# A change to a kernel

A Trainium2 kernel in raw Bass. Each change is traced through the code before it is run; then its result is given, and at the end why.

## The inputs

From the reference program:

~~~python
kernel_name = 'mk_xattn_ffn_d1_seqx_r4_3cdfb0'
~~~

The reference program's inputs, by name, type and shape:

~~~text
x: float32 [128, 128, 256]
ctx_1024: float32 [128, 128, 256]
L0_xattn_Wq: float32 [256, 256]
L0_xattn_bq: float32 [256]
L0_xattn_Wk: float32 [256, 256]
L0_xattn_bk: float32 [256]
L0_xattn_Wv: float32 [256, 256]
L0_xattn_bv: float32 [256]
L0_xattn_Wo: float32 [256, 256]
L0_xattn_bo: float32 [256]
L0_ffn_W1: float32 [256, 128]
L0_ffn_b1: float32 [128]
L0_ffn_W2: float32 [128, 8]
L0_ffn_b2: float32 [8]
L0_ffn_expert_W: float32 [8, 256, 256]
L0_ffn_expert_b: float32 [8, 256]
~~~

## The kernel

This version passes the check below. Parts that the changes do not touch are left out, as marked.

~~~python
import concourse.bass as bass
from concourse import mybir
from contextlib import ExitStack
F32 = mybir.dt.float32
F32R = mybir.dt.float32r
BF16 = mybir.dt.bfloat16
U32 = mybir.dt.uint32
I32 = mybir.dt.int32
ALU = mybir.AluOpType
ACT = mybir.ActivationFunctionType
def build(nc, x, ctx, wq, bq, wk, bk, wv, bv, wo, bo, w1, b1, w2, b2, we, be, out):
    TILES, P, D = x.shape
    KC = D // P
    E = we.shape[0]
    FF = w1.shape[1]
    C = 32
    NCH = P // C
    PAIRS = D // C
    HD = C // 2
    EPS = 1e-5
    TOKENS = TILES * P
    CAP = TOKENS + P
    SPARE = E * CAP
    ROW = D + 4
    MEAN, RSTD, TOKEN = D, D + 2, D + 3
    NOBODY = 1 << 20
    SLOTS = TILES + E
    STAGES = 5
    RING = 8
    WEIGHTS = 16 * 12
    EXPERTS = 16 * (E + 1)
    POOL_MADE = 18
    MADE = 7
    FILL_STEPS = E + 4 + 3 * (E - 1) + 4
    with ExitStack() as stack:
        def sb(name, shape, dt=F32):
            return stack.enter_context(nc.sbuf_tensor(name, shape, dt))
        def bank(name):
            return stack.enter_context(nc.psum_tensor(name, [P, 512], F32))
        def sem(name):
            return stack.enter_context(nc.semaphore(name))
        buckets = nc.dram_tensor("buckets", (SPARE + P, ROW), F32, kind="Internal").ap()
        ident = sb("ident", [P, P])
        tri = sb("tri", [P, P])
        before = sb("before", [P, P], BF16)
        ones = sb("ones", [P, P], BF16)
        chunk_mask = sb("chunk_mask", [P, 2 * PAIRS, C])
        head_sel = sb("head_sel", [P, 2])
        neg_half = sb("neg_half", [P, 1])
# ... lines 50 to 57 left out
        bias_qkv = sb("bias_qkv", [P, 3 * D])
        bias_o = sb("bias_o", [P, D])
# ... lines 60 to 73 left out
        w1_sb = sb("w1_sb", [P, KC, FF])
        w2_sb = sb("w2_sb", [FF, E])
        x_in = sb("x_in", [P, 2, D])
        ctx_in = sb("ctx_in", [P, 2, D])
        st1 = sb("st1", [P, 6])
        mv1 = sb("mv1", [P, 2])
# ... lines 80 to 84 left out
        qk = sb("qk", [P, 2 * D])
# ... lines 86 to 104 left out
        xb = sb("xb", [P, 2, D])
        row = sb("row", [P, 2, ROW])
        st2 = sb("st2", [P, 6])
        ve2 = sb("ve2", [P, 1])
        x2n = sb("x2n", [P, D])
        x2_f = sb("x2_f", [P, D])
# ... lines 111 to 124 left out
        one_e = sb("one_e", [1, E])
        jump = sb("jump", [1, E])
        step_row = sb("step_row", [1, SLOTS])
        slot_e = sb("slot_e", [1, SLOTS])
        slot_row = sb("slot_row", [1, SLOTS])
        slot_used = sb("slot_used", [1, SLOTS])
        expert_of = sb("expert_of", [1, SLOTS], I32)
        row_of = sb("row_of", [1, SLOTS], I32)
        rows2 = sb("rows2", [P, RING, ROW])
        x3n = sb("x3n", [P, 2, D])
        x3_hi = sb("x3_hi", [P, 2, D], F32R)
        x3_lo = sb("x3_lo", [P, 2, D], F32R)
        sums = sb("sums", [P, RING, D])
        token = sb("token", [P, RING], U32)
        b_xc = bank("b_xc")
        b_qk = bank("b_qk")
        b_v = bank("b_v")
        b_sc = bank("b_sc")
        b_st = bank("b_st")
        b_y = bank("b_y")
        b_z = bank("b_z")
        b_o = bank("b_o")
# ... lines 147 to 153 left out
        s_x = [sem("s_x0"), sem("s_x1")]
# ... lines 155 to 159 left out
        s_mv1 = sem("s_mv1")
# ... lines 161 to 163 left out
        s_xb = sem("s_xb")
# ... lines 165 to 167 left out
        s_qk = sem("s_qk")
        s_v = sem("s_v")
        s_qkb = sem("s_qkb")
        s_vb = sem("s_vb")
# ... lines 172 to 184 left out
        s_o = sem("s_o")
# ... lines 186 to 193 left out
        s_x1s = sem("s_x1s")
# ... lines 195 to 197 left out
        s_rstd2 = sem("s_rstd2")
        s_token = sem("s_token")
        s_x2n = sem("s_x2n")
        s_x2T = sem("s_x2T")
        s_x2f = sem("s_x2f")
        s_hid = sem("s_hid")
# ... lines 204 to 214 left out
        s_outs = [sem(f"s_outs{r}") for r in range(RING)]
        s_x3n = sem("s_x3n")
        s_x3T = sem("s_x3T")
        s_x3h = sem("s_x3h")
        s_x3l = sem("s_x3l")
        s_prod = sem("s_prod")
        s_sums = sem("s_sums")
        s_tok2 = sem("s_tok2")
        block = stack.enter_context(nc.Block())
        def n(t, per=1, k=0):
            i, d = t
            return 2 * per * i + per * d + k
        def half(t):
            i, d = t
            return i + d // 2
        def slot(t):
            return t[1] % 2
        def schedule(eng, step):
            def one(i, u, live):
                step(*((i, u - k) if live(k) else None for k in range(STAGES)))
            lead = STAGES + STAGES % 2
            for j in range(lead):
                one(j // 2, j % 2, lambda k: j - k >= 0)
            with eng.Fori(lead // 2, TILES // 2, 1) as i:
                for u in range(2):
                    one(i, u, lambda k: True)
            for j in range(TILES, TILES + STAGES - 1):
                one(j // 2, j % 2, lambda k: j - k < TILES)
        def tile_no(t):
            return 2 * t[0] + t[1] if isinstance(t[0], int) else TILES
        def of(dram, t):
            return dram.rearrange("(i u) p n -> i u p n", u=2)[bass.ds(half(t), 1), slot(t), :, :]\
                .rearrange("o p n -> (o p) n")
        def m(t, per=1, k=0):
            i, d = t
            return RING * per * i + per * d + k
        def turn(t):
            i, d = t
            return i + d // RING
        def slot_schedule(eng, step, begin=lambda first, how_many: None):
            begin((0, 0), RING - 2)
            for j in range(RING):
                step(*((0, j - k) if j - k >= 0 else None for k in range(3)))
            with eng.Fori(1, SLOTS // RING, 1) as i:
                begin((i, -2), RING)
                for u in range(RING):
                    step(*((i, u - k) for k in range(3)))
            begin((SLOTS // RING, -2), 2)
            for j in range(SLOTS, SLOTS + 2):
                step(*((j // RING, j % RING - k) if j - k < SLOTS else None for k in range(3)))
        def slot_no_of(t):
            return RING * t[0] + t[1] if isinstance(t[0], int) else SLOTS
        @block.sync
        def _(sp):
            for k, w in enumerate((wq, wk, wv, wo)):
                sp.dma_start(stage_small[:, :, k * D:(k + 1) * D],
                             w.rearrange("(k p) n -> p k n", p=P)).then_inc(s_wld, 16)
            sp.dma_start(w1_sb[:, :, :], w1.rearrange("(k p) n -> p k n", p=P)).then_inc(s_wld, 16)
            sp.dma_start(w2_sb[:, :], w2).then_inc(s_wld, 16)
            for k, b in enumerate((bq, bk, bv)):
                sp.dma_start(bias_qkv[:, k * D:(k + 1) * D],
                             b.rearrange("(o n) -> o n", o=1).to_broadcast((P, D))).then_inc(s_wld, 16)
            sp.dma_start(bias_o[:, :], bo.rearrange("(o n) -> o n", o=1).to_broadcast((P, D))).then_inc(s_wld, 16)
            sp.dma_start(bias_1[:, :], b1.rearrange("(n o) -> n o", o=1)).then_inc(s_wld, 16)
            sp.dma_start(bias_2[:, :], b2.rearrange("(o n) -> o n", o=1).to_broadcast((P, E))).then_inc(s_wld, 16)
            def load_experts():
                for e in range(E):
                    sp.dma_start(stage_w[:, :, e, :], we[e, :, :].rearrange("(k p) n -> p k n", p=P)).then_inc(s_eld, 16)
                sp.dma_start(stage_be[:, :, :], be.rearrange("(o e) n -> o e n", o=1)).then_inc(s_eld, 16)
                sp.wait_ge(s_const, POOL_MADE)
                sp.dma_start(buckets[SPARE:SPARE + P, :], pad_row[:, :]).then_inc(s_spare, 16)
            def step(norm, project, attend, merge, route):
                if norm:
                    if tile_no(norm) >= 2:
                        sp.wait_ge(s_xb, n(norm, k=-1))
                        sp.wait_ge(s_xn, n(norm, k=-1))
                    sp.dma_start(x_in[:, slot(norm), :], of(x, norm)).then_inc(s_x[slot(norm)], 16)
                    if tile_no(norm) >= 2:
                        sp.wait_ge(s_t1, n(norm, k=-1))
                    sp.dma_start(ctx_in[:, slot(norm), :], of(ctx, norm)).then_inc(s_ctx[slot(norm)], 16)
                    if tile_no(norm) == 1:
                        load_experts()
            schedule(sp, step)
            for s in range(2):
                sp.wait_ge(s_bucket[s], 16 * (TILES // 2))
            sp.wait_ge(s_pad, 16 * E)
            sp.wait_ge(s_spare, 16)
            sp.wait_ge(s_fill, FILL_STEPS)
            def slot_step(load, transpose, multiply):
                if load:
                    r = load[1] % RING
                    first_row = sp.value_load(row_of[0:1, bass.ds(m(load), 1)], min_val=0, max_val=SPARE)
                    if slot_no_of(load) >= RING:
                        sp.wait_ge(s_outs[r], 16 * turn(load))
                    sp.dma_start(rows2[:, r, :], buckets[bass.ds(first_row, P), :]).then_inc(s_rows2[r], 16)
            slot_schedule(sp, slot_step)
        @block.gpsimd
        def _(pool):
            pool.memset(ident[:, :], 0.0).then_inc(s_const, 1)
            pool.memset(tri[:, :], 1.0).then_inc(s_const, 1)
            pool.memset(before[:, :], 1.0).then_inc(s_const, 1)
            pool.memset(ones[:, :], 1.0).then_inc(s_const, 1)
# ... lines 317 to 334 left out
                               base=0, pattern=[[1, P]], channel_multiplier=-1).then_inc(s_const, 1)
            pool.affine_select(out=before[:, :], in_=before[:, :], compare_op=ALU.is_gt, fill=0.0,
                               base=0, pattern=[[1, P]], channel_multiplier=-1).then_inc(s_const, 1)
            pool.memset(pad_row[:, TOKEN:TOKEN + 1].bitcast(U32), NOBODY).then_inc(s_const, 1)
            pool.wait_ge(s_wld, WEIGHTS)
            def step(norm, project, attend, merge, route):
                if norm:
                    pool.wait_ge(s_mv1, n(norm, k=1))
                    pool.tensor_tensor(ve1[:, :], mv1[:, 1:2], eps_col[:, :], ALU.add).then_inc(s_ve1, 1)
                    pool.wait_ge(s_ve1, n(norm, k=1))
                    pool.tensor_tensor(rstd1[:, :], ve1[:, :], neg_half[:, :], ALU.pow).then_inc(s_rstd1, 1)
                if merge:
                    pool.wait_ge(s_res, n(merge, k=1))
                    pool.wait_ge(s_rz, n(merge, k=1))
                    pool.tensor_tensor(att[:, :], res[:, :], rz[:, :], ALU.mult).then_inc(s_att, 1)
                if attend:
                    pool.wait_ge(s_zinv, n(attend, k=1))
                    pool.tensor_tensor(z_prod[:, :], z[:, :], z_inv[:, :], ALU.mult).then_inc(s_zprod, 1)
                if project:
                    if tile_no(project) >= 2:
                        pool.wait_ge(s_x1s, n(project, k=-1))
                    pool.wait_ge(s_x[slot(project)], 16 * half(project) + 16)
                    pool.tensor_tensor(xb[:, slot(project), :], x_in[:, slot(project), :], bias_o[:, :],
                                       ALU.add).then_inc(s_xb, 1)
                if merge:
                    pool.wait_ge(s_mv2, n(merge, k=1))
                    pool.tensor_tensor(ve2[:, :], row[:, slot(merge), MEAN + 1:MEAN + 2], eps_col[:, :],
                                       ALU.add).then_inc(s_ve2, 1)
                    pool.wait_ge(s_ve2, n(merge, k=1))
                    pool.tensor_tensor(row[:, slot(merge), RSTD:RSTD + 1], ve2[:, :], neg_half[:, :],
                                       ALU.pow).then_inc(s_rstd2, 1)
                    pool.tensor_copy(row[:, slot(merge), TOKEN:TOKEN + 1].bitcast(U32),
                                     tokens[:, bass.ds(n(merge), 1)]).then_inc(s_token, 1)
                if route:
                    pool.wait_ge(s_place, n(route, k=1))
                    pool.wait_ge(s_token, n(route, k=1))
                    pool.tensor_tensor(onehots[:, :], onehots[:, :], onehot[:, :], ALU.add).then_inc(s_hots, 1)
                    pool.indirect_dma_start(buckets, bass.IndirectOffsetOnAxis(place[:, slot(route):slot(route) + 1], 0),
                                            row[:, slot(route), :], None).then_inc(s_bucket[slot(route)], 16)
            schedule(pool, step)
            pool.wait_ge(s_count, 3)
            for e in range(E):
                pool.indirect_dma_start(buckets, bass.IndirectOffsetOnAxis(pad_place[:, e:e + 1], 0),
                                        pad_row[:, :], None).then_inc(s_pad, 16)
            def slot_step(load, transpose, multiply):
                if multiply:
                    pool.wait_ge(s_sums, m(multiply, k=1))
                    pool.wait_ge(s_tok2, m(multiply, k=1))
                if load:
                    r = load[1] % RING
                    pool.wait_ge(s_rows2[r], 16 * turn(load) + 16)
                    pool.tensor_tensor(token[:, r:r + 1], rows2[:, r, TOKEN:TOKEN + 1].bitcast(U32), zero_u[:, :],
                                       ALU.add).then_inc(s_tok2, 1)
                if multiply:
                    r = multiply[1] % RING
                    pool.indirect_dma_start(out.rearrange("t p n -> (t p) n"),
                                            bass.IndirectOffsetOnAxis(token[:, r:r + 1], 0), sums[:, r, :], None,
                                            bounds_check=TOKENS - 1, oob_is_err=False).then_inc(s_outs[r], 16)
            slot_schedule(pool, slot_step)
            for r in range(RING):
                pool.wait_ge(s_outs[r], 16 * (SLOTS // RING))
        @block.scalar
        def _(act):
# ... lines 398 to 404 left out
            def step(norm, project, attend, merge, route):
                if attend:
                    if tile_no(attend) >= 1:
                        act.wait_ge(s_rz, n(attend))
                    act.wait_ge(s_z, n(attend, k=1))
                    act.activation(z[:, :], b_z[:, 0:D], ACT.Copy).then_inc(s_zc, 1)
                    act.activation(z_ln[:, :], b_z[:, 0:D], ACT.Ln).then_inc(s_zc, 1)
                    act.wait_ge(s_zc, n(attend, 2, 2))
                    act.activation(z_inv[:, :], z_ln[:, :], ACT.Exp, scale=-1.0).then_inc(s_zinv, 1)
                if project:
                    act.wait_ge(s_qkb, n(project, k=1))
                    act.activation(qk_exp[:, :], qk[:, :], ACT.Exp).then_inc(s_exp, 1)
                if route:
                    act.wait_ge(s_x2T, n(route, k=1))
                    act.activation(x2_f[:, :], b_z[:, 0:D], ACT.Copy).then_inc(s_x2f, 1)
                if attend:
                    act.wait_ge(s_states, n(attend, k=1))
                    act.activation(state[C:2 * C, :, :], b_st[C:2 * C, 0:D].rearrange("p (a b) -> p a b", b=C),
                                   ACT.Copy).then_inc(s_state, 1)
                    act.activation(state[2 * C:P, :, :], b_st[2 * C:P, 0:D].rearrange("p (a b) -> p a b", b=C),
                                   ACT.Copy).then_inc(s_state, 1)
                if project:
                    act.activation(qk_pos[:, :], qk[:, :], ACT.Relu).then_inc(s_exp, 1)
                if route:
                    act.wait_ge(s_hid, n(route, k=1))
                    act.activation(hT[:, :], b_y[0:FF, 0:P], ACT.Relu, bias=bias_1[:, :]).then_inc(s_hT, 1)
                if norm:
                    act.wait_ge(s_t1, n(norm, k=1))
                    act.activation(xc_hi[:, :], b_xc[:, :], ACT.Copy).then_inc(s_xch, 1)
                if norm and tile_no(norm) == 2:
                    act.wait_ge(s_eld, EXPERTS)
                    act.activation(be_hi[:, :, :], stage_be[:, :, :], ACT.Copy).then_inc(s_ehi, 1)
                if norm and 2 <= tile_no(norm) < 2 + KC:
                    piece = tile_no(norm) - 2
                    act.activation(we_hi[:, piece, :, :], stage_w[:, piece, :, :], ACT.Copy).then_inc(s_ehi, 1)
                if merge:
                    act.wait_ge(s_attT, n(merge, k=1))
                    act.activation(attT_hi[:, :], b_sc[:, 0:D], ACT.Copy).then_inc(s_ath, 1)
                if project:
                    act.wait_ge(s_qkT, n(project, k=1))
                    for h in range(2):
                        act.activation(qsel[:, slot(project), :, h, :], qkT[:, 0, :, :], ACT.Copy,
                                       scale=head_sel[:, h:h + 1]).then_inc(s_qsel, 1)
                if attend:
                    act.wait_ge(s_o, n(attend, k=1))
                    act.activation(res0[:, :, :],
                                   b_o[:, :].rearrange("p (a h b) -> p a h b", h=2, b=C)[:, :, 0, :],
                                   ACT.Copy, scale=head_sel[:, 0:1]).then_inc(s_res0, 1)
            schedule(act, step)
            def slot_step(load, transpose, multiply):
                if transpose:
                    act.wait_ge(s_x3T, m(transpose, k=1))
                    act.activation(x3_hi[:, transpose[1] % 2, :], (b_xc, b_sc)[transpose[1] % 2][:, 0:D],
                                   ACT.Copy).then_inc(s_x3h, 1)
            slot_schedule(act, slot_step)
        @block.vector
        def _(dve):
# ... lines 462 to 465 left out
            for c in range(NCH):
                dve.memset(head_sel[C * c:C * c + HD, 0:1], 1.0)
                last = dve.memset(head_sel[C * c:C * c + HD, 1:2], 0.0)
            last.then_inc(s_cst, 1)
            dve.wait_ge(s_const, POOL_MADE)
            for c in range(NCH):
                for h in range(2 * PAIRS):
                    last = dve.tensor_copy(chunk_mask[C * c:C * c + C, h, :], tri[C * c:C * c + C, C * c:C * c + C])
            last.then_inc(s_cst, 1)
            dve.wait_ge(s_hi, 3)
            dve.tensor_tensor(wqkv_lo[:, :, :], stage_small[:, :, 0:3 * D], wqkv_hi[:, :, :].bitcast(F32),
                              ALU.subtract).then_inc(s_cst, 1)
            dve.tensor_tensor(wo_lo[:, :, :], stage_small[:, :, 3 * D:4 * D], wo_hi[:, :, :].bitcast(F32),
                              ALU.subtract).then_inc(s_cst, 1)
            dve.wait_ge(s_cst, MADE)
            def step(norm, project, attend, merge, route):
                if norm:
                    dve.wait_ge(s_x[slot(norm)], 16 * half(norm) + 16)
                    dve.bn_stats(st1[:, :], x_in[:, slot(norm), :]).then_inc(s_st1, 1)
                    dve.wait_ge(s_st1, n(norm, k=1))
                if route:
                    dve.wait_ge(s_rstd2, n(route, k=1))
                    dve.tensor_scalar(x2n[:, :], row[:, slot(route), 0:D], row[:, slot(route), MEAN:MEAN + 1],
                                      row[:, slot(route), RSTD:RSTD + 1], ALU.subtract, ALU.mult).then_inc(s_x2n, 1)
                if norm:
                    dve.bn_aggr(mv1[:, :], st1[:, :]).then_inc(s_mv1, 1)
                if project:
                    dve.wait_ge(s_qk, n(project, k=1))
                    dve.tensor_tensor(qk[:, :], b_qk[:, :], bias_qkv[:, 0:2 * D], ALU.add).then_inc(s_qkb, 1)
                if project:
                    dve.wait_ge(s_v, n(project, k=1))
                    dve.tensor_tensor(v[:, slot(project), :], b_v[:, 0:D], bias_qkv[:, 2 * D:3 * D],
                                      ALU.add).then_inc(s_vb, 1)
                if norm:
                    dve.wait_ge(s_rstd1, n(norm, k=1))
                    if tile_no(norm) >= 1:
                        dve.wait_ge(s_t1, n(norm))
                    dve.tensor_scalar(xn[:, :], x_in[:, slot(norm), :], mv1[:, 0:1], rstd1[:, 0:1],
                                      ALU.subtract, ALU.mult).then_inc(s_xn, 1)
                if attend:
                    dve.wait_ge(s_sc, n(attend, k=1))
                    dve.tensor_tensor(scores[:, :, :, :].rearrange("p a h b -> p (a h b)"), b_sc[:, :],
                                      chunk_mask[:, :, :].rearrange("p a b -> p (a b)"), ALU.mult).then_inc(s_scores, 1)
                if project:
                    dve.wait_ge(s_exp, n(project, 2, 2))
                    dve.scalar_tensor_tensor(qkp[:, :], qk_exp[:, :], 1.0, qk_pos[:, :], ALU.min, ALU.add).then_inc(s_qkp, 1)
                if route:
                    dve.wait_ge(s_lgp, n(route, k=1))
                    dve.tensor_tensor(logits[:, :], b_z[:, 0:E], bias_2[:, :], ALU.add).then_inc(s_pick, 1)
                    dve.wait_ge(s_pick, n(route, 3, 1))
                if merge:
                    dve.wait_ge(s_ath, n(merge, k=1))
                    dve.tensor_tensor(attT_lo[:, :], b_sc[:, 0:D], attT_hi[:, :].bitcast(F32), ALU.subtract).then_inc(s_atl, 1)
                if route:
                    dve.max(top[:, :], logits[:, :]).then_inc(s_pick, 1)
# ... lines 521 to 526 left out
                if norm:
                    dve.wait_ge(s_xch, n(norm, k=1))
                    dve.tensor_tensor(xc_lo[:, :], b_xc[:, :], xc_hi[:, :].bitcast(F32), ALU.subtract).then_inc(s_xcl, 1)
                if route:
                    if tile_no(route) >= 1:
# ... lines 532 to 534 left out
                if norm and tile_no(norm) == 3:
                    dve.wait_ge(s_ehi, 1)
                    dve.tensor_tensor(be_lo[:, :, :], stage_be[:, :, :], be_hi[:, :, :].bitcast(F32),
                                      ALU.subtract).then_inc(s_elo, 1)
                if norm and 3 <= tile_no(norm) < 3 + KC:
                    piece = tile_no(norm) - 3
                    dve.wait_ge(s_ehi, 2 + piece)
                    dve.tensor_tensor(we_lo[:, piece, :, :], stage_w[:, piece, :, :], we_hi[:, piece, :, :].bitcast(F32),
                                      ALU.subtract).then_inc(s_elo, 1)
                if merge:
                    dve.wait_ge(s_y, n(merge, k=1))
                    dve.wait_ge(s_xb, n(merge, k=1))
                    if tile_no(merge) >= 2:
                        dve.wait_ge(s_bucket[slot(merge)], 16 * half(merge))
                    dve.tensor_tensor(row[:, slot(merge), 0:D], b_y[:, 0:D], xb[:, slot(merge), :], ALU.add).then_inc(s_x1s, 1)
                    dve.wait_ge(s_x1s, n(merge, k=1))
                    dve.bn_stats(st2[:, :], row[:, slot(merge), 0:D]).then_inc(s_st2, 1)
                    dve.wait_ge(s_st2, n(merge, k=1))
                if attend:
                    dve.wait_ge(s_res0, n(attend, k=1))
                    dve.scalar_tensor_tensor(resT[:, :, :],
                                             b_o[:, :].rearrange("p (a h b) -> p a h b", h=2, b=C)[:, :, 1, :],
                                             head_sel[:, 1:2], res0[:, :, :], ALU.mult, ALU.add).then_inc(s_resT, 1)
                if merge:
                    dve.bn_aggr(row[:, slot(merge), MEAN:MEAN + 2], st2[:, :]).then_inc(s_mv2, 1)
                if attend:
                    dve.wait_ge(s_zprod, n(attend, k=1))
# ... lines 562 to 565 left out
                if route:
# ... lines 567 to 570 left out
                    dve.tensor_scalar(place[:, slot(route):slot(route) + 1], pick[:, 0:1], float(CAP), rank[:, 0:1],
                                      ALU.mult, ALU.add).then_inc(s_place, 1)
            schedule(dve, step)
            done = [0]
            def chain(ins):
                done[0] += 1
                ins.then_inc(s_fill, 1)
                dve.wait_ge(s_fill, done[0])
            dve.wait_ge(s_count, 1)
            dve.tensor_copy(count[:, :], b_v[:, 0:E]).then_inc(s_count, 1)
            dve.wait_ge(s_count, 2)
            dve.tensor_tensor(pad_place[:, :], count[:, :], pad_at[:, :], ALU.add).then_inc(s_count, 1)
            for e in range(E):
                chain(dve.tensor_scalar(over[:, :], multiples[:, :], count[0:1, e:e + 1], None, ALU.is_lt, ALU.add,
# ... lines 585 to 587 left out
            chain(dve.tensor_scalar(slot_row[:, :], slot_no[:, :], float(P), None, ALU.mult))
            chain(dve.memset(slot_e[:, :], 0.0))
            for e in range(E - 1):
                chain(dve.tensor_scalar(step_row[:, :], slot_no[:, :], fill_sum[:, e:e + 1], jump[:, e:e + 1],
                                        ALU.is_ge, ALU.mult))
                chain(dve.tensor_tensor(slot_row[:, :], slot_row[:, :], step_row[:, :], ALU.add))
                chain(dve.scalar_tensor_tensor(slot_e[:, :], slot_no[:, :], fill_sum[:, e:e + 1], slot_e[:, :],
                                               ALU.is_ge, ALU.add))
            chain(dve.tensor_scalar(slot_used[:, :], slot_no[:, :], fill_sum[:, E - 1:E], None, ALU.is_lt))
            chain(dve.scalar_tensor_tensor(slot_row[:, :], slot_row[:, :], float(SPARE), slot_used[:, :],
                                           ALU.subtract, ALU.mult))
            chain(dve.tensor_scalar(row_of[:, :], slot_row[:, :], float(SPARE), None, ALU.add))
            chain(dve.tensor_copy(expert_of[:, :], slot_e[:, :]))
            assert done[0] == FILL_STEPS
            def slot_step(load, transpose, multiply):
                if transpose:
                    dve.wait_ge(s_x3h, m(transpose, k=1))
                    dve.tensor_tensor(x3_lo[:, transpose[1] % 2, :], (b_xc, b_sc)[transpose[1] % 2][:, 0:D],
                                      x3_hi[:, transpose[1] % 2, :].bitcast(F32), ALU.subtract).then_inc(s_x3l, 1)
                if load:
                    r = load[1] % RING
                    dve.wait_ge(s_rows2[r], 16 * turn(load) + 16)
                    if slot_no_of(load) >= 2:
                        dve.wait_ge(s_x3T, m(load, k=-1))
                    dve.tensor_scalar(x3n[:, load[1] % 2, :], rows2[:, r, 0:D], rows2[:, r, MEAN:MEAN + 1],
                                      rows2[:, r, RSTD:RSTD + 1], ALU.subtract, ALU.mult).then_inc(s_x3n, 1)
                if multiply:
                    r = multiply[1] % RING
                    dve.wait_ge(s_prod, m(multiply, k=1))
                    if slot_no_of(multiply) >= RING:
                        dve.wait_ge(s_outs[r], 16 * turn(multiply))
                    dve.tensor_tensor(sums[:, r, :], (b_qk, b_v)[multiply[1] % 2][:, 0:D], rows2[:, r, 0:D],
                                      ALU.add).then_inc(s_sums, 1)
            slot_schedule(dve, slot_step)
        @block.tensor
        def _(pe):
# ... lines 624 to 626 left out
            def split_product(dst, lhs_hi, lhs_lo, rhs_hi, rhs_lo, last_of_group=True):
                parts = [(k, a, b) for k in range(KC) for a, b in
                         ((lhs_hi, rhs_hi), (lhs_hi, rhs_lo), (lhs_lo, rhs_hi))]
                for i, (k, a, b) in enumerate(parts):
                    last = pe.matmul(dst, a(k), b(k), start=(i == 0), stop=(last_of_group and i == len(parts) - 1))
                return last
            def rows(c):
                return slice(C * c, C * c + C)
            def step(norm, project, attend, merge, route):
                a = slot(attend) if attend else 0
                def score(pairs):
                    for p in pairs:
                        for c in range(NCH):
                            last = pe.matmul(b_sc[rows(c), 2 * C * p:2 * C * (p + 1)], qkT[rows(c), 1, p, :],
                                             qsel[rows(c), a, p, :, :], start=True, stop=True)
                    return last
                def attention(pairs):
                    for p in pairs:
                        for c in range(NCH):
                            last = pe.matmul(b_o[rows(c), 2 * C * p:2 * C * (p + 1)], v[rows(c), a, C * p:C * p + C],
                                             scores[rows(c), p, :, :], start=True, stop=(c == 0))
                        for c in range(1, NCH):
                            last = pe.matmul(b_o[rows(c), 2 * C * p:2 * C * (p + 1)], state[rows(c), p, :],
                                             qsel[rows(c), a, p, :, :], start=False, stop=True)
                    return last
                def project_to(dst, of_ctx, first):
                    at = D * of_ctx
                    return split_product(dst, lambda k: xc_hi[:, at + k * P:at + (k + 1) * P],
                                         lambda k: xc_lo[:, at + k * P:at + (k + 1) * P],
                                         lambda k: wqkv_hi[:, k, first:first + D], lambda k: wqkv_lo[:, k, first:first + D])
                if attend:
                    pe.wait_ge(s_qkp, n(attend, k=1))
                    if tile_no(attend) >= 3:
                        pe.wait_ge(s_pick, n(attend, 3, -8))
                    pe.matmul(b_z[:, 0:D], tri[:, :], qkp[:, 0:D], start=True, stop=True).then_inc(s_z, 1)
                if attend:
                    pe.wait_ge(s_qkT, n(attend, k=1))
                    pe.wait_ge(s_qsel, n(attend, 2, 2))
                if project:
                    pe.wait_ge(s_xcl, n(project, k=1))
                    if tile_no(project) >= 1:
                        pe.wait_ge(s_qkb, n(project))
                    project_to(b_qk[:, 0:D], 0, 0)
                if attend:
                    score(range(0, PAIRS // 2))
                if project:
                    project_to(b_qk[:, D:2 * D], 1, D).then_inc(s_qk, 1)
                if project:
                    if tile_no(project) >= 4:
                        pe.wait_ge(s_rank, n(project, k=-3))
                    project_to(b_v[:, 0:D], 1, 2 * D).then_inc(s_v, 1)
                if attend:
                    pe.wait_ge(s_vb, n(attend, k=1))
                    for p in range(PAIRS):
                        for c in range(NCH - 1, 0, -1):
                            last = pe.matmul(b_st[rows(c), C * p:C * p + C], qkp[0:C * c, D + C * p:D + C * p + C],
                                             v[0:C * c, a, C * p:C * p + C], start=True, stop=True)
                    last.then_inc(s_states, 1)
                if route:
                    pe.wait_ge(s_x2n, n(route, k=1))
                    if attend:
                        pe.wait_ge(s_zc, n(attend, 2, 2))
                    for k in range(KC):
                        last = pe.transpose(b_z[:, k * P:(k + 1) * P], x2n[:, k * P:(k + 1) * P], ident[:, :])
                    last.then_inc(s_x2T, 1)
                if attend:
                    score(range(PAIRS // 2, PAIRS)).then_inc(s_sc, 1)
                if route:
                    pe.wait_ge(s_x2f, n(route, k=1))
                    for k in range(KC):
                        last = pe.matmul(b_y[0:FF, 0:P], w1_sb[:, k, :], x2_f[:, k * P:(k + 1) * P],
                                         start=(k == 0), stop=(k == KC - 1))
                    last.then_inc(s_hid, 1)
                if norm:
                    pe.wait_ge(s_xn, n(norm, k=1))
                    pe.wait_ge(s_ctx[slot(norm)], 16 * half(norm) + 16)
                    for k in range(KC):
                        pe.transpose(b_xc[:, k * P:(k + 1) * P], xn[:, k * P:(k + 1) * P], ident[:, :])
                    for k in range(KC):
                        last = pe.transpose(b_xc[:, D + k * P:D + (k + 1) * P],
                                            ctx_in[:, slot(norm), k * P:(k + 1) * P], ident[:, :])
                    last.then_inc(s_t1, 1)
                if attend:
                    pe.wait_ge(s_state, n(attend, 2, 2))
                    if tile_no(attend) >= 1:
                        pe.wait_ge(s_resT, n(attend))
                    pe.wait_ge(s_scores, n(attend, k=1))
                if merge:
                    pe.wait_ge(s_att, n(merge, k=1))
                    for k in range(KC):
                        last = pe.transpose(b_sc[:, k * P:(k + 1) * P], att[:, k * P:(k + 1) * P], ident[:, :])
                    last.then_inc(s_attT, 1)
                if route:
                    pe.wait_ge(s_hT, n(route, k=1))
                    pe.matmul(b_z[:, 0:E], hT[:, :], w2_sb[:, :], start=True, stop=True).then_inc(s_lgp, 1)
                if attend:
                    attention(range(0, PAIRS // 2))
                if merge:
                    pe.wait_ge(s_atl, n(merge, k=1))
                    split_product(b_y[:, 0:D],
                                  lambda k: attT_hi[:, k * P:(k + 1) * P], lambda k: attT_lo[:, k * P:(k + 1) * P],
                                  lambda k: wo_hi[:, k, :], lambda k: wo_lo[:, k, :]).then_inc(s_y, 1)
                if attend:
                    attention(range(PAIRS // 2, PAIRS)).then_inc(s_o, 1)
                if route:
                    pe.wait_ge(s_hot, n(route, k=1))
                    if project:
                        pe.wait_ge(s_vb, n(project, k=1))
                    if tile_no(route) >= 1:
                        pe.wait_ge(s_hots, n(route))
                    pe.matmul(b_v[:, D:D + E], before[:, :], onehot[:, :], start=True, stop=False)
                    pe.matmul(b_v[:, D:D + E], ones[:, :], onehots[:, :], start=False, stop=True).then_inc(s_ranked, 1)
            schedule(pe, step)
            pe.wait_ge(s_hots, TILES)
            pe.wait_ge(s_rank, TILES)
            pe.matmul(b_v[:, 0:E], ones[:, :], onehots[:, :], start=True, stop=True).then_inc(s_count, 1)
            pe.wait_ge(s_fill, FILL_STEPS)
            pe.wait_ge(s_elo, 1 + KC)
            experts = []
            def load_experts(first, how_many):
                for k in range(how_many):
                    experts.append(pe.value_load(expert_of[0:1, bass.ds(m(first, k=k), 1)], min_val=0, max_val=E - 1))
            def slot_step(load, transpose, multiply):
                if transpose:
                    h = transpose[1] % 2
                    pe.wait_ge(s_x3n, m(transpose, k=1))
                    if slot_no_of(transpose) >= 2:
                        pe.wait_ge(s_x3l, m(transpose, k=-1))
                    for k in range(KC):
                        last = pe.transpose((b_xc, b_sc)[h][:, k * P:(k + 1) * P], x3n[:, h, k * P:(k + 1) * P], ident[:, :])
                    last.then_inc(s_x3T, 1)
                if multiply:
                    h = multiply[1] % 2
                    e = experts.pop(0)
                    pe.wait_ge(s_x3l, m(multiply, k=1))
                    if slot_no_of(multiply) >= 2:
                        pe.wait_ge(s_sums, m(multiply, k=-1))
                    dst = (b_qk, b_v)[h][:, 0:D]
                    split_product(dst,
                                  lambda k: x3_hi[:, h, k * P:(k + 1) * P], lambda k: x3_lo[:, h, k * P:(k + 1) * P],
                                  lambda k: we_hi[:, k, bass.ds(e, 1), :], lambda k: we_lo[:, k, bass.ds(e, 1), :],
                                  last_of_group=False)
                    pe.matmul(dst, ones_row[:, :], be_hi[0:1, bass.ds(e, 1), :], start=False, stop=False)
                    pe.matmul(dst, ones_row[:, :], be_lo[0:1, bass.ds(e, 1), :], start=False, stop=True)\
                        .then_inc(s_prod, 1)
            slot_schedule(pe, slot_step, load_experts)
_INS = ["x", "ctx_1024", "L0_xattn_Wq", "L0_xattn_bq", "L0_xattn_Wk", "L0_xattn_bk", "L0_xattn_Wv",
        "L0_xattn_bv", "L0_xattn_Wo", "L0_xattn_bo", "L0_ffn_W1", "L0_ffn_b1", "L0_ffn_W2", "L0_ffn_b2",
        "L0_ffn_expert_W", "L0_ffn_expert_b"]
def kernel(**inputs):
# ... lines 777 to 781 left out
    for name in _INS:
        a = np.ascontiguousarray(inputs[name])
        arrays[f"in_{name}"] = a
        args.append(nc.dram_tensor(f"in_{name}", a.shape, mybir.dt.from_np(a.dtype), kind="ExternalInput").ap())
    out = nc.dram_tensor("out", arrays["in_x"].shape, F32, kind="ExternalOutput").ap()
# ... lines 787 to 789 left out
~~~

## The check

Each version is built for the chip and then run in the instruction-level simulator with its race detector on. The run must end, and the outputs must be finite and agree with the reference within bounds. A version can fail by a data race, a semaphore race, a deadlock, NaN or inf, wrong values, a read of memory that it has not written, or a refusal by the build. The simulator fills memory that was never written with NaN and refuses most reads of bytes that still belong to an earlier tile.

## Change 1, to the kernel above

~~~diff
--- before.py
+++ after.py
@@ -31,7 +31,7 @@
     EXPERTS = 16 * (E + 1)
     POOL_MADE = 18
     MADE = 7
-    FILL_STEPS = E + 4 + 3 * (E - 1) + 4
+    FILL_STEPS = E + 4 + 3 * (E - 1) + 5
     with ExitStack() as stack:
         def sb(name, shape, dt=F32):
             return stack.enter_context(nc.sbuf_tensor(name, shape, dt))
@@ -40,6 +40,8 @@
         def sem(name):
             return stack.enter_context(nc.semaphore(name))
         buckets = nc.dram_tensor("buckets", (SPARE + P, ROW), F32, kind="Internal").ap()
+        row_of = sb("row_of", [1, SLOTS], I32)
+        expert_of = sb("expert_of", [1, SLOTS + 4], I32)
         ident = sb("ident", [P, P])
         tri = sb("tri", [P, P])
         before = sb("before", [P, P], BF16)
@@ -128,8 +130,6 @@
         slot_e = sb("slot_e", [1, SLOTS])
         slot_row = sb("slot_row", [1, SLOTS])
         slot_used = sb("slot_used", [1, SLOTS])
-        expert_of = sb("expert_of", [1, SLOTS], I32)
-        row_of = sb("row_of", [1, SLOTS], I32)
         rows2 = sb("rows2", [P, RING, ROW])
         x3n = sb("x3n", [P, 2, D])
         x3_hi = sb("x3_hi", [P, 2, D], F32R)
@@ -252,7 +252,7 @@
             i, d = t
             return i + d // RING
         def slot_schedule(eng, step, begin=lambda first, how_many: None):
-            begin((0, 0), RING - 2)
+            begin((0, -2), RING)
             for j in range(RING):
                 step(*((0, j - k) if j - k >= 0 else None for k in range(3)))
             with eng.Fori(1, SLOTS // RING, 1) as i:
@@ -300,14 +300,21 @@
             sp.wait_ge(s_pad, 16 * E)
             sp.wait_ge(s_spare, 16)
             sp.wait_ge(s_fill, FILL_STEPS)
+            first_rows = []
+            def load_rows(first, how_many):
+                if how_many == RING:
+                    first_rows.extend(nc.values_load_multi_w_load_instructions(
+                        row_of[0:1, bass.ds(m(first, k=2), how_many)], [mybir.EngineType.SP], min_val=0, max_val=SPARE,
+                        skip_runtime_bounds_check_because="the tables are computed on the chip within these bounds")[1])
             def slot_step(load, transpose, multiply):
                 if load:
                     r = load[1] % RING
-                    first_row = sp.value_load(row_of[0:1, bass.ds(m(load), 1)], min_val=0, max_val=SPARE)
+                    first_row = first_rows.pop(0)
                     if slot_no_of(load) >= RING:
-                        sp.wait_ge(s_outs[r], 16 * turn(load))
+                        sp.wait_ge(s_sums, m(load, k=1 - RING))
+                        sp.wait_ge(s_tok2, m(load, k=1 - RING))
                     sp.dma_start(rows2[:, r, :], buckets[bass.ds(first_row, P), :]).then_inc(s_rows2[r], 16)
-            slot_schedule(sp, slot_step)
+            slot_schedule(sp, slot_step, load_rows)
         @block.gpsimd
         def _(pool):
             pool.memset(ident[:, :], 0.0).then_inc(s_const, 1)
@@ -338,6 +345,12 @@
             pool.memset(pad_row[:, TOKEN:TOKEN + 1].bitcast(U32), NOBODY).then_inc(s_const, 1)
             pool.wait_ge(s_wld, WEIGHTS)
             def step(norm, project, attend, merge, route):
+                if project:
+                    if tile_no(project) >= 2:
+                        pool.wait_ge(s_x1s, n(project, k=-1))
+                    pool.wait_ge(s_x[slot(project)], 16 * half(project) + 16)
+                    pool.tensor_tensor(xb[:, slot(project), :], x_in[:, slot(project), :], bias_o[:, :],
+                                       ALU.add).then_inc(s_xb, 1)
                 if norm:
                     pool.wait_ge(s_mv1, n(norm, k=1))
                     pool.tensor_tensor(ve1[:, :], mv1[:, 1:2], eps_col[:, :], ALU.add).then_inc(s_ve1, 1)
@@ -350,12 +363,6 @@
                 if attend:
                     pool.wait_ge(s_zinv, n(attend, k=1))
                     pool.tensor_tensor(z_prod[:, :], z[:, :], z_inv[:, :], ALU.mult).then_inc(s_zprod, 1)
-                if project:
-                    if tile_no(project) >= 2:
-                        pool.wait_ge(s_x1s, n(project, k=-1))
-                    pool.wait_ge(s_x[slot(project)], 16 * half(project) + 16)
-                    pool.tensor_tensor(xb[:, slot(project), :], x_in[:, slot(project), :], bias_o[:, :],
-                                       ALU.add).then_inc(s_xb, 1)
                 if merge:
                     pool.wait_ge(s_mv2, n(merge, k=1))
                     pool.tensor_tensor(ve2[:, :], row[:, slot(merge), MEAN + 1:MEAN + 2], eps_col[:, :],
@@ -383,6 +390,8 @@
                 if load:
                     r = load[1] % RING
                     pool.wait_ge(s_rows2[r], 16 * turn(load) + 16)
+                    if slot_no_of(load) >= RING:
+                        pool.wait_ge(s_outs[r], 16 * turn(load))
                     pool.tensor_tensor(token[:, r:r + 1], rows2[:, r, TOKEN:TOKEN + 1].bitcast(U32), zero_u[:, :],
                                        ALU.add).then_inc(s_tok2, 1)
                 if multiply:
@@ -492,10 +501,6 @@
                 if project:
                     dve.wait_ge(s_qk, n(project, k=1))
                     dve.tensor_tensor(qk[:, :], b_qk[:, :], bias_qkv[:, 0:2 * D], ALU.add).then_inc(s_qkb, 1)
-                if project:
-                    dve.wait_ge(s_v, n(project, k=1))
-                    dve.tensor_tensor(v[:, slot(project), :], b_v[:, 0:D], bias_qkv[:, 2 * D:3 * D],
-                                      ALU.add).then_inc(s_vb, 1)
                 if norm:
                     dve.wait_ge(s_rstd1, n(norm, k=1))
                     if tile_no(norm) >= 1:
@@ -506,6 +511,10 @@
                     dve.wait_ge(s_sc, n(attend, k=1))
                     dve.tensor_tensor(scores[:, :, :, :].rearrange("p a h b -> p (a h b)"), b_sc[:, :],
                                       chunk_mask[:, :, :].rearrange("p a b -> p (a b)"), ALU.mult).then_inc(s_scores, 1)
+                if project:
+                    dve.wait_ge(s_v, n(project, k=1))
+                    dve.tensor_tensor(v[:, slot(project), :], b_v[:, 0:D], bias_qkv[:, 2 * D:3 * D],
+                                      ALU.add).then_inc(s_vb, 1)
                 if project:
                     dve.wait_ge(s_exp, n(project, 2, 2))
                     dve.scalar_tensor_tensor(qkp[:, :], qk_exp[:, :], 1.0, qk_pos[:, :], ALU.min, ALU.add).then_inc(s_qkp, 1)
@@ -597,13 +606,10 @@
             chain(dve.scalar_tensor_tensor(slot_row[:, :], slot_row[:, :], float(SPARE), slot_used[:, :],
                                            ALU.subtract, ALU.mult))
             chain(dve.tensor_scalar(row_of[:, :], slot_row[:, :], float(SPARE), None, ALU.add))
-            chain(dve.tensor_copy(expert_of[:, :], slot_e[:, :]))
+            chain(dve.memset(expert_of[:, 0:2], 0))
+            chain(dve.tensor_copy(expert_of[:, 2:2 + SLOTS], slot_e[:, :]))
             assert done[0] == FILL_STEPS
             def slot_step(load, transpose, multiply):
-                if transpose:
-                    dve.wait_ge(s_x3h, m(transpose, k=1))
-                    dve.tensor_tensor(x3_lo[:, transpose[1] % 2, :], (b_xc, b_sc)[transpose[1] % 2][:, 0:D],
-                                      x3_hi[:, transpose[1] % 2, :].bitcast(F32), ALU.subtract).then_inc(s_x3l, 1)
                 if load:
                     r = load[1] % RING
                     dve.wait_ge(s_rows2[r], 16 * turn(load) + 16)
@@ -611,6 +617,10 @@
                         dve.wait_ge(s_x3T, m(load, k=-1))
                     dve.tensor_scalar(x3n[:, load[1] % 2, :], rows2[:, r, 0:D], rows2[:, r, MEAN:MEAN + 1],
                                       rows2[:, r, RSTD:RSTD + 1], ALU.subtract, ALU.mult).then_inc(s_x3n, 1)
+                if transpose:
+                    dve.wait_ge(s_x3h, m(transpose, k=1))
+                    dve.tensor_tensor(x3_lo[:, transpose[1] % 2, :], (b_xc, b_sc)[transpose[1] % 2][:, 0:D],
+                                      x3_hi[:, transpose[1] % 2, :].bitcast(F32), ALU.subtract).then_inc(s_x3l, 1)
                 if multiply:
                     r = multiply[1] % RING
                     dve.wait_ge(s_prod, m(multiply, k=1))
@@ -667,8 +677,6 @@
                     if tile_no(project) >= 1:
                         pe.wait_ge(s_qkb, n(project))
                     project_to(b_qk[:, 0:D], 0, 0)
-                if attend:
-                    score(range(0, PAIRS // 2))
                 if project:
                     project_to(b_qk[:, D:2 * D], 1, D).then_inc(s_qk, 1)
                 if project:
@@ -682,6 +690,8 @@
                             last = pe.matmul(b_st[rows(c), C * p:C * p + C], qkp[0:C * c, D + C * p:D + C * p + C],
                                              v[0:C * c, a, C * p:C * p + C], start=True, stop=True)
                     last.then_inc(s_states, 1)
+                if attend:
+                    score(range(0, PAIRS // 2))
                 if route:
                     pe.wait_ge(s_x2n, n(route, k=1))
                     if attend:
@@ -691,12 +701,6 @@
                     last.then_inc(s_x2T, 1)
                 if attend:
                     score(range(PAIRS // 2, PAIRS)).then_inc(s_sc, 1)
-                if route:
-                    pe.wait_ge(s_x2f, n(route, k=1))
-                    for k in range(KC):
-                        last = pe.matmul(b_y[0:FF, 0:P], w1_sb[:, k, :], x2_f[:, k * P:(k + 1) * P],
-                                         start=(k == 0), stop=(k == KC - 1))
-                    last.then_inc(s_hid, 1)
                 if norm:
                     pe.wait_ge(s_xn, n(norm, k=1))
                     pe.wait_ge(s_ctx[slot(norm)], 16 * half(norm) + 16)
@@ -706,6 +710,12 @@
                         last = pe.transpose(b_xc[:, D + k * P:D + (k + 1) * P],
                                             ctx_in[:, slot(norm), k * P:(k + 1) * P], ident[:, :])
                     last.then_inc(s_t1, 1)
+                if route:
+                    pe.wait_ge(s_x2f, n(route, k=1))
+                    for k in range(KC):
+                        last = pe.matmul(b_y[0:FF, 0:P], w1_sb[:, k, :], x2_f[:, k * P:(k + 1) * P],
+                                         start=(k == 0), stop=(k == KC - 1))
+                    last.then_inc(s_hid, 1)
                 if attend:
                     pe.wait_ge(s_state, n(attend, 2, 2))
                     if tile_no(attend) >= 1:
@@ -721,13 +731,13 @@
                     pe.matmul(b_z[:, 0:E], hT[:, :], w2_sb[:, :], start=True, stop=True).then_inc(s_lgp, 1)
                 if attend:
                     attention(range(0, PAIRS // 2))
+                if attend:
+                    attention(range(PAIRS // 2, PAIRS)).then_inc(s_o, 1)
                 if merge:
                     pe.wait_ge(s_atl, n(merge, k=1))
                     split_product(b_y[:, 0:D],
                                   lambda k: attT_hi[:, k * P:(k + 1) * P], lambda k: attT_lo[:, k * P:(k + 1) * P],
                                   lambda k: wo_hi[:, k, :], lambda k: wo_lo[:, k, :]).then_inc(s_y, 1)
-                if attend:
-                    attention(range(PAIRS // 2, PAIRS)).then_inc(s_o, 1)
                 if route:
                     pe.wait_ge(s_hot, n(route, k=1))
                     if project:
@@ -744,9 +754,12 @@
             pe.wait_ge(s_elo, 1 + KC)
             experts = []
             def load_experts(first, how_many):
-                for k in range(how_many):
-                    experts.append(pe.value_load(expert_of[0:1, bass.ds(m(first, k=k), 1)], min_val=0, max_val=E - 1))
+                experts.extend(nc.values_load_multi_w_load_instructions(
+                    expert_of[0:1, bass.ds(m(first, k=2), how_many)], [mybir.EngineType.PE], min_val=0, max_val=E - 1,
+                    skip_runtime_bounds_check_because="the tables are computed on the chip within these bounds")[1])
             def slot_step(load, transpose, multiply):
+                if not multiply and load:
+                    experts.pop(0)
                 if transpose:
                     h = transpose[1] % 2
                     pe.wait_ge(s_x3n, m(transpose, k=1))
~~~

### Trace

1. The hunks in order.
- `FILL_STEPS`: last term 4 becomes 5; waited on by SP and PE, asserted on DVE.
- `row_of`, `expert_of`: declared earlier; `expert_of` is 4 int32 wider.
- `slot_schedule`: first `begin` is `((0, -2), RING)`.
- SP slots: rows loaded eight at a time; the wait on `s_outs[r]` becomes waits on `s_sums` and `s_tok2`.
- Pool `step`: the `project` block (`s_x1s`, `s_x`, `xb`, `s_xb`) moves to the front of the step.
- Pool slots: new wait on `s_outs[r]` before `token`.
- DVE `step`: the `v` add (`b_v`, `s_v`, `s_vb`) moves after `scores`.
- DVE tables: memset of `expert_of[0:2]`, copy to `2:2+SLOTS`. DVE slots: `x3n` now before `x3_lo`.
- PE `step`: first `score` half after the `b_st` matmuls; the `b_y` hidden matmuls after the `b_xc` transposes; second `attention` half before `b_y` output product.
- PE slots: multi-value load of experts, with a pop while there is no `multiply`.

2. Table indices. Does the two-column shift of `expert_of` match the pops? The first window starts at m((0,-2),k=2) = 0 and takes columns 0..7: two zeros, then slots 0..5. At j=0 and j=1 `if not multiply and load: experts.pop(0)` drops the zeros, and j=2 pops slot 0. Window i starts at 8i, which holds slot 8i-2; its first multiply is (i,-2). The tail reads columns SLOTS and SLOTS+1, inside SLOTS+4, and both are written by the copy. The windows match.

3. `row_of` has no shift: window 0 reads 0..7, window i reads 8i..8i+7, and the tail call with `how_many` 2 is skipped. Load (i,u) pops row 8i+u. Eight loads take eight pops. The chain count also grows by exactly one memset, matching the constant's extra one. `nc.values_load_multi_w_load_instructions` is a helper whose inside is not printed; nothing printed speaks against its arguments.

4. SP reuse of `rows2`. Load l waits `s_sums` >= l-7, so slot l-8 has been summed, and `s_tok2` >= l-7, so its token was read. The x3n read of slot l-8 precedes its `s_prod` through `s_x3n`, `s_x3T` and `s_x3l`, hence also the sum. The outgoing DMA reads `sums` and `token`, not `rows2`; both keep waits on `s_outs`: DVE before `sums`, Pool before `token`. For l=8 Pool waits 16 on ring 0, issued by its own slot step 2. Closed.

5. DVE slots. `x3n` for load l waits `s_x3T` >= l-1, meaning slot l-2, transposed in PE's step l-1. That transpose needs x3n of l-2 and `s_x3l` >= l-3, all issued in earlier DVE steps. No cycle.

6. DVE `v` add after `scores`. Can PE reach `s_sc` without the moved `s_vb`? In step j, PE waits `s_vb` for the attend tile j-2, added in DVE step j-1. The second score half needs `s_x2n`, earlier in DVE's step, and `s_zc` from ACT. So no wait on this step's `s_vb` precedes `s_sc`. Overwriting `b_v[:, 0:D]` was held by `s_qkp` of the attend tile, and qkp still follows the `v` add in DVE's FIFO, so that order is kept too.

7. PE reorders. `b_y[0:FF]` for route is still written before `s_hT` and before the merge product, and its earlier reader, the x1s add of that tile, precedes `s_x2n`. The `b_xc` transposes still follow the `s_xcl` wait. `s_xn` is produced on DVE ahead of its `s_lgp` wait, so the transposes do not need the hidden matmul. `attention` halves now run together; `b_o` is guarded by `s_resT` before both. The printed lines close these.

8. Pool `step` move. The block now stands first:
`pool.wait_ge(s_x1s, n(project, k=-1))`, then `xb`, and only afterwards the `norm` block with `s_mv1`, `ve1` and `rstd1`. Which merge does the wait need? In step j, project is tile j-1, so the value is j-2. DVE raises `s_x1s` once per merge, and value j-2 means tile j-3 is merged. Stage k=3 of step j is exactly tile j-3, so the wait names DVE work of the same step.

9. What does DVE need before that add in the same step? By hand:
- Step 0: project absent; Pool makes rstd1 of tile 0, `s_rstd1` = 1.
- Step 1: project tile 0, no `s_x1s` wait; `s_x[0]` >= 16 arrives; then `s_rstd1` = 2.
- Step 2: project tile 1, `tile_no` 1, no wait; then `s_rstd1` = 3.
- Step 3: `one(1, 1, ...)`; project = (1,0), `tile_no` 2; Pool waits `s_x1s` >= 2+0-1 = 1. No merge has happened, since merge = (1,-2), tile 0, is first live in this step. `s_x1s` = 0.

10. DVE in step 3: `bn_stats` and `bn_aggr` of tile 3, the `qk` add, then `dve.wait_ge(s_rstd1, n(norm, k=1))` with norm = (1,1), value 4. The fourth increment is on Pool's second `norm` instruction, behind the blocked wait. DVE's add into `row`, with `.then_inc(s_x1s, 1)`, stands far below that wait in program order.

11. Could another path free either? The printed increment of `s_x1s` is only the DVE merge add, and of `s_rstd1` only Pool's pow. The left-out DVE lines in this step (521-526, 532-534) lie after the `s_rstd1` wait, so DVE cannot reach them. Engine streams run in program order, so neither wait can be skipped. In the old order Pool made rstd1, att and z_prod before waiting on `s_x1s`, which let DVE go on; the move reverses precisely this. The merge itself also needs Pool's `att` (`s_att`, then `s_attT`, `s_y`), which is behind the same wait: a second closed loop.

12. Is step 3 always met? `lead` is 6, and the first six steps have a live norm for j-0 >= 0, so it is unrolled and unconditional. SP's step-3 loads need `s_xb` >= 2, raised in Pool's steps 1 and 2, so data arrival does not alter the cycle.

13. Weighing. The slot-phase changes and the DVE and PE moves close. The Pool move makes a certain cycle on any schedule: Pool waits for `s_x1s` 1 while DVE waits for `s_rstd1` 4. It is met in the fourth pipeline step, before any expert slot work. The forecast is a hang.

Verdict before the run: it deadlocks (chance of passing: 2 in 100).

### Result

The version deadlocked.

~~~text
DeadlockException: Deadlock detected!
simulate(): machine quiescent with 11 timeline(s) still parked — deadlock:
  Core 0: PL waits for DVE, DVE waits for PL.
  The program has branches, so an instruction said to be still to come may never run.
  Core 0: PL is stuck at I-333 (EventSemaphore, just before kernel.py:352): s_x1s (Sem150) is 0 and must be >= 1. DVE I-1163 (TensorTensor, kernel.py:558) would add 1, but comes 11 instructions after I-1143, where DVE is stuck; 7 more instructions would add to it.
  Core 0: DVE is stuck at I-1143 (EventSemaphore, just before kernel.py:508): s_rstd1 (Sem118) is 3 and must be >= 4. PL I-338 (TensorTensor, kernel.py:358) would add 1, but comes 3 instructions after I-333, where PL is stuck; 4 more instructions would add to it.
  Core 0: PE is stuck at I-2035 (EventSemaphore, just before kernel.py:708): s_xn (Sem119) is 3 and must be >= 4. DVE I-1144 (TensorScalarPtr, kernel.py:508) would add 1, but comes 1 instruction after I-1143, where DVE is stuck; 4 more instructions would add to it.
~~~

## Trying a fix

Steps 8 to 11 found this fault. In the message, PL's line holds `s_x1s` at 0 against 1 and DVE's line holds `s_rstd1` at 3 against 4; PE's `s_xn` 3 against 4 follows. Pool's `project` wait must stand behind `rstd1` and also `att`, which the awaited merge needs.

~~~diff
--- before.py
+++ after.py
@@ -346,10 +346,4 @@
             pool.wait_ge(s_wld, WEIGHTS)
             def step(norm, project, attend, merge, route):
-                if project:
-                    if tile_no(project) >= 2:
-                        pool.wait_ge(s_x1s, n(project, k=-1))
-                    pool.wait_ge(s_x[slot(project)], 16 * half(project) + 16)
-                    pool.tensor_tensor(xb[:, slot(project), :], x_in[:, slot(project), :], bias_o[:, :],
-                                       ALU.add).then_inc(s_xb, 1)
                 if norm:
                     pool.wait_ge(s_mv1, n(norm, k=1))
@@ -364,4 +358,10 @@
                     pool.wait_ge(s_zinv, n(attend, k=1))
                     pool.tensor_tensor(z_prod[:, :], z[:, :], z_inv[:, :], ALU.mult).then_inc(s_zprod, 1)
+                if project:
+                    if tile_no(project) >= 2:
+                        pool.wait_ge(s_x1s, n(project, k=-1))
+                    pool.wait_ge(s_x[slot(project)], 16 * half(project) + 16)
+                    pool.tensor_tensor(xb[:, slot(project), :], x_in[:, slot(project), :], bias_o[:, :],
+                                       ALU.add).then_inc(s_xb, 1)
                 if merge:
                     pool.wait_ge(s_mv2, n(merge, k=1))
~~~

Pool again produces `rstd1`, `att` and `z_prod` before it waits for the merge, so DVE and PE can reach the `s_x1s` increment. Counts and space do not change. The hang hid everything after step 3: the reordered PE and DVE work, the wider `expert_of` windows and the `rows2` reuse. Their printed waits close, but the multi-value load helper and the left-out lines remain a risk. Chance of passing: 87 in 100.

The patched version passed the check.

The run confirms that the cycle is gone and that no second fault shows in the check (not run on a chip). The patch cures the fault, but gives up the change's early `xb`. Directly after `att` would likely serve too, subject to left-out lines. The forecast's "The hang hid everything after step 3: the reordered PE and DVE work" is partly wrong: steps 0 to 2 already ran some of it. No hunk was tested alone.

## Why change 1 failed

The deciding rule comes from the code and the message: a wait must not stand ahead of the same engine's work that its own producer needs. Before the change, Pool issued `rstd1`, `att` and `z_prod` ahead of the same wait, which made it harmless. The Trainium skill's page on debugging hangs lists an unsatisfiable set of semaphore waits as a cause of hangs, and its PSUM page calls these queues strict FIFO. A chip would therefore hang too (not run).

The trace in hindsight. The forecast of the trace was right. Steps 8 to 10 decided it, and the message prints the values that they worked out by hand.

One statement is incomplete. Step 11 gives "The left-out DVE lines in this step (521-526, 532-534)", but 562 to 565 and 567 to 570 are also left out of that `step`. All four groups follow the `s_rstd1` wait, so the conclusion stands.

The second loop in step 11, through `att`, follows from the code; of the two loops, the message shows only that of `s_rstd1` and `s_x1s`. The failing run never reached the slot phase that steps 2 to 5 close. The patched version keeps that code as the change wrote it and passed, which agrees with those steps. Step 3 left the inside of the load helper open; the same pass shows that its use here builds and gives right values.

To carry over. When a block with a wait is moved earlier in one engine's pipelined step, find the step in which the awaited increment is made, and check that its producer does not first need an instruction now standing behind the wait; run by hand the first step in which the wait's guard is true.
